# A change to a kernel

A Trainium2 kernel in raw Bass for eight cores. Each change is traced through the code before it is run; then its result is given, and at the end why.

## The inputs

From the reference program:

~~~python
kernel_name = 'mk_dlrm_tower_d1_rec_r8_9a5cf5'
~~~

The reference program's inputs, by name, type and shape, before any split over the cores:

~~~text
dense_ctx: float32 [512, 16]
ids: int32 [512, 48]
tbl_0: float32 [125000, 32]
tbl_1: float32 [1250, 32]
tbl_2: float32 [1000, 32]
tbl_3: float32 [1000, 32]
tbl_4: float32 [125000, 32]
tbl_5: float32 [1250, 32]
tbl_6: float32 [1250, 32]
tbl_7: float32 [1250, 32]
tbl_8: float32 [1250, 32]
tbl_9: float32 [12500, 32]
tbl_10: float32 [1000, 32]
tbl_11: float32 [1250, 32]
tbl_12: float32 [1250, 32]
tbl_13: float32 [1250, 32]
tbl_14: float32 [1000, 32]
tbl_15: float32 [12500, 32]
tbl_16: float32 [12500, 32]
tbl_17: float32 [125000, 32]
tbl_18: float32 [1000, 32]
tbl_19: float32 [12500, 32]
tbl_20: float32 [125000, 32]
tbl_21: float32 [125000, 32]
tbl_22: float32 [12500, 32]
tbl_23: float32 [1250, 32]
tbl_24: float32 [1000, 32]
tbl_25: float32 [1000, 32]
tbl_26: float32 [1000, 32]
tbl_27: float32 [12500, 32]
tbl_28: float32 [1000, 32]
tbl_29: float32 [12500, 32]
tbl_30: float32 [1250, 32]
tbl_31: float32 [125000, 32]
tbl_32: float32 [1250, 32]
tbl_33: float32 [12500, 32]
tbl_34: float32 [1250, 32]
tbl_35: float32 [1000, 32]
tbl_36: float32 [1250, 32]
tbl_37: float32 [12500, 32]
tbl_38: float32 [1250, 32]
tbl_39: float32 [1250, 32]
tbl_40: float32 [1000, 32]
tbl_41: float32 [1000, 32]
tbl_42: float32 [12500, 32]
tbl_43: float32 [1000, 32]
tbl_44: float32 [12500, 32]
tbl_45: float32 [1000, 32]
tbl_46: float32 [1250, 32]
tbl_47: float32 [1000, 32]
W_top1: float32 [208, 512]
b_top1: float32 [512]
W_top2: float32 [512, 256]
b_top2: float32 [256]
W_top3: float32 [256, 1]
L0_rec_W0: float32 [2304, 128]
L0_rec_b0: float32 [128]
L0_rec_W1: float32 [3072, 128]
L0_rec_b1: float32 [128]
~~~

## The kernel

This version passes the check below. Parts that the changes do not touch are left out, as marked.

~~~python
from collections import namedtuple
from contextlib import ExitStack
import numpy as np
import concourse.bass as bass
from concourse import mybir
F32 = mybir.dt.float32
F32R = mybir.dt.float32r
F16 = mybir.dt.float16
I32 = mybir.dt.int32
ALU = mybir.AluOpType
ACT = mybir.ActivationFunctionType
AX_X = mybir.AxisListType.X
CORES = 8
NF, K = 48, 32
BATCH = 512 // CORES
C0, HID = 128, 64
N = 512
TB = N // K
TILES = BATCH // TB
NB = 6
NG = 16
NJ1 = HID // NG
NFB = NF // NB
HALF = N // 2
N1, N2, ND = 512, 256, 16
M1, M2 = N1 // 128, N2 // 128
N_BIAS = 2 + M1 + 2 * M2
O_ROW = 64
LANES0 = O_ROW + NF
X0_ROWS = [slice(0, O_ROW), slice(O_ROW, LANES0)]
GATHERS0 = TB // 2
QUARTER = HALF // 2
FPG = 128 // TB
GATHERS = NF // FPG
IDS = GATHERS0 + (TILES - 1) * GATHERS
XLO = 64
XROWS = XLO + NF
COVER = [
# ... lines 39 to 54 left out
]
NI0 = (NB, 4)
CH0, CH1 = sum(NI0), NB * NJ1
SEL_A1, SEL_A0, SEL_B = 0, NJ1, NJ1 + 2
NSEL = SEL_B + NB
W1_LOADS = [slice(0, 1), slice(1, 2), slice(2, NJ1)]
W_LOTS = [[slice(0, NB), slice(NB, CH0)], [slice(NB * j, NB * (j + 1)) for j in range(NJ1)]]
B_PARTS = [(0, 3), (3, NB)]
WARM_UP = 11
Step = namedtuple("Step", "q layer tile j half D P F")
def make_steps():
    plan = [
        (0, 0, 0, 0, 2, 0, 4), (0, 0, 1, 0, 2, 0, 2), (0, 0, 0, 1, 0, 3, 3), (0, 0, 1, 1, 0, 2, 2),
        (1, 0, 0, 0, 0, 3, 3), (1, 0, 1, 0, 0, 3, 3), (1, 0, 0, 1, 0, 3, 3), (1, 0, 1, 1, 0, 3, 3),
    ]
    layer_1 = [
        [None, None, (1, 3, 2), (1, 3, 2)],
        [(1, 3, 2), (1, 3, 2), (2, 3, 1), (1, 3, 2)],
        [(0, 4, 2), (1, 4, 1), (2, 3, 1), (0, 4, 2)],
        [(0, 4, 2), (1, 4, 1), (2, 3, 1), (2, 2, 2)],
    ]
    layer_0 = [(1, 3, 2), (1, 2, 1)]
    plan += [(0, 1, j, None, *layer_0[j]) for j in range(2)]
    plan += [(1, 0, j, None, *layer_1[0][j]) for j in range(2, NJ1)]
    for t in range(1, TILES):
        if t < TILES - 1:
            plan += [(0, t + 1, j, None, *layer_0[j]) for j in range(2)]
        plan += [(1, t, j, None, *layer_1[t][j]) for j in range(NJ1)]
    return [Step(q, *p) for q, p in enumerate(plan)]
STEPS = make_steps()
# ... lines 85 to 87 left out
D_MOST, P_MOST, F_MOST = 2, 4, 2
DEPTH = 3
B_SLOTS = 3
GATHERS_FIRST = 3
GATHER_AFTER = (2, 3, 3, 6, 8, 9, 10, 11, 12)
assert GATHERS_FIRST + len(GATHER_AFTER) == (TILES - 2) * GATHERS
SPLIT_LOTS = [[slice(lot.start, lot.stop - min(s.F for s in STEPS if (s.layer, s.j) == (layer, j)))
               for j, lot in enumerate(lots)] for layer, lots in enumerate(W_LOTS)]
def find(layer, tile, j, half=None):
    return next(s for s in STEPS if (s.layer, s.tile, s.j) == (layer, tile, j) and s.half in (None, half))
def before(kind, q):
    return sum({"D": s.D, "P": s.P, "F": s.F}[kind] for s in STEPS[:max(q, 0)])
def steps_with(kind, q):
    return sum({"D": s.D, "P": s.P}[kind] > 0 for s in STEPS[:max(q + 1, 0)])
def lots_of(count):
    return [slice(i, min(i + 2, count)) for i in range(0, count, 2)]
def product_lots(s):
    return lots_of(s.P) if s.P == P_MOST else [slice(0, s.P)]
def cols(s):
    return (0, N) if s.half is None else (s.half * HALF, HALF)
def closes(s):
    return s.j == (NJ1 - 1 if s.layer else len(NI0) - 1)
A_DEPTH = 3
MAKE = {s.q: (s.q - A_DEPTH, 0) for s in STEPS}
# ... lines 112 to 122 left out
SPLIT_K_IN = {t: find(0, t, 1).q + 3 for t in range(1, TILES)}
SPLIT_X_AFTER = {t: (find(1, 0, 0, 0) if t == 1 else STEPS[find(0, t, 0).q - 3]) for t in range(1, TILES)}
def pair_lanes():
    rows = np.full((2, CH0, 128), -1)
    done = set()
    for j in range(2):
        for i in range(NI0[j]):
            for big_f in range(len(COVER)):
                for lane, g in enumerate(COVER[big_f][j]):
# ... lines 132 to 136 left out
                    if f != g:
                        rows[1, NB * j + i, NFB * lane + big_f] = g * NF + f
    assert len(done) == NF * (NF + 1) // 2
    return rows
def selections():
    a0 = np.zeros((128, 2, 128), np.float32)
    a1 = np.zeros((128, NJ1, 128), np.float32)
    b = np.zeros((128, NB, 128), np.float32)
    for lane in range(128):
        big_g, big_f = divmod(lane, NFB)
        for j in range(2):
            g = COVER[big_f][j][big_g]
            a0[[g, XLO + g], j, lane] = 1
        for j in range(NJ1):
            a1[[NJ1 * big_g + j, HID + NJ1 * big_g + j], j, lane] = 1
        for i in range(NB):
            b[[NB * big_f + i, O_ROW + NB * big_f + i], i, lane] = 1
    return np.concatenate([a1, a0, b], axis=1).reshape(128, -1).astype(np.float16)
def tower_kernel(nc, tables, ids, select, w0_pairs, bias_w1, dense_t, wt1, wt2, y):
    with ExitStack() as ctx:
        def sb(name, shape, dt):
            return ctx.enter_context(nc.sbuf_tensor(name, shape, dt))
        def bank(name):
            return ctx.enter_context(nc.psum_tensor(name, [128, N], F32))
        def sem(name):
            return ctx.enter_context(nc.semaphore(name))
        ids_and_bases = sb("ids_and_bases", [128, 2, IDS], I32)
        rows = sb("rows", [128, IDS], I32)
        x0 = sb("x0", [128, HALF], F32)
        gathered = sb("gathered", [128, TILES - 1, GATHERS * K], F32)
        x_raw = sb("x_raw", [NF, 2, N], F32)
        x_dram = [nc.dram_tensor(f"x_{t}", (GATHERS, FPG, TB, K), F32, kind="Internal").ap() for t in range(TILES)]
        x_stack = sb("x_stack", [128, 2, N], F32R)
        k_stack = sb("k_stack", [128, 2, N], F32R)
        sel = sb("sel", [128, SEL_B, 128], F32R)
        B = sb("B", [128, B_SLOTS, NB, N], F32)
        at = (nc.sbuf_base + 31) // 32 * 32
        c_p = sb("c_p", [128, DEPTH, P_MOST * N], F32)
        lo_p = nc.alloc_sbuf_tensor_at("lo_p", [128, DEPTH, P_MOST * N], F32R, offset=at)
        c_f = sb("c_f", [128, DEPTH, F_MOST * N], F32)
        hi_p = sb("hi_p", [128, DEPTH, P_MOST * N], F32R)
# ... lines 178 to 192 left out
        h2 = sb("h2", [128, M2, BATCH], F32)
        y_sb = sb("y_sb", [1, BATCH], F32)
        flat_p = c_p[:].rearrange("p a n -> p (a n)")
        sel_raw = flat_p[:, 0:NSEL * 64].bitcast(F16).rearrange("p (s l) -> p s l", s=NSEL)
        pairs_raw = flat_p[:, NSEL * 64:NSEL * 64 + 2 * CH0 * C0].rearrange("p (h s l) -> p h s l", h=2, s=CH0)
        x0_parts = hi_p[:, 0, 0:4 * HALF].rearrange("p (t h n) -> p t h n", t=2, h=2)
        sel_b0 = hi_p[:, 0, 4 * HALF:4 * HALF + NB * 128].rearrange("p (s l) -> p s l", s=NB)
        z0 = [bank("z0_even"), bank("z0_odd")]
        z1 = bank("z1")
        A = [bank(f"A_{i}") for i in range(A_DEPTH)]
        c_d = [bank("c_d_even"), bank("c_d_odd")]
        b_banks = [A[2], z0[1], z1]
        last = STEPS[-1].q
# ... lines 206 to 208 left out
        def sums_of(s):
            c, n = cols(s)
            if s.layer and s.tile == TILES - 1:
                return [(z[:, 0:HALF], slice(half * HALF, (half + 1) * HALF)) for half, z in enumerate((z0[1], z0[0]))]
            if s.layer:
                return [(z1[:, c:c + n], slice(0, n))]
            return [(z0[s.half if s.tile == 0 else (s.tile + 1) % 2][:, c:c + n], slice(0, n))]
        def part(buffer, s, count, depth=DEPTH):
            n = cols(s)[1]
            return buffer[:, s.q % depth, 0:count * n].rearrange("p (c n) -> p c n", n=n)
        ids_in = sem("ids_in")
        sel_in = sem("sel_in")
# ... lines 221 to 224 left out
        rows_ready = sem("rows_ready")
        x0_in = [sem(f"x0_in_{half}") for half in range(2)]
        x0_hi = sem("x0_hi")
        x0_lo = sem("x0_lo")
        b0_psum = sem("b0_psum")
        b0_ready = sem("b0_ready")
        gather_done = [sem(f"gather_done_{t}") for t in range(TILES)]
        x_hi = sem("x_hi")
# ... lines 233 to 237 left out
        x0_zeroed = sem("x0_zeroed")
        sel_b0_ready = sem("sel_b0_ready")
        sel_ready = sem("sel_ready")
# ... lines 241 to 243 left out
        A_ready = sem("A_ready")
        prod_d = sem("prod_d")
        prod_p = sem("prod_p")
        prod_f = sem("prod_f")
# ... lines 248 to 268 left out
        block = ctx.enter_context(nc.Block())
        def relus_before(tile, half=None):
            return (half or 0) if tile == 0 else tile + 1
        def wait_summed(eng, s):
            assert s.P or s.D
            if s.P:
                eng.wait_ge(used_p, steps_with("P", s.q))
            else:
                eng.wait_ge(used_d, steps_with("D", s.q))
        def wait_f_free(eng, s):
            if s.q >= DEPTH:
                eng.wait_ge(used_f, s.q - DEPTH + 1)
        def wait_d_free(eng, s):
            if steps_with("D", s.q - DEPTH):
                eng.wait_ge(used_d, steps_with("D", s.q - DEPTH))
        def wait_p_free(eng, s):
            if steps_with("P", s.q - DEPTH):
                eng.wait_ge(used_p, steps_with("P", s.q - DEPTH))
        @block.sync
        def _(sp):
            sp.dma_start(ids_and_bases[:], ids.rearrange("p (h i) -> p h i", h=2)).then_inc(ids_in, 16)
            sp.dma_start(sel_raw, select.rearrange("p (s l) -> p s l", s=NSEL)).then_inc(sel_in, 16)
            sp.dma_start(pairs_raw, w0_pairs.rearrange("p (h s l) -> p h s l", h=2, s=CH0)).then_inc(w0_in, 16)
            for n, lot in enumerate(W1_LOADS):
                if n:
                    sp.wait_ge(x0_in[n - 1], 16 * (GATHERS0 // 2))
                here = slice(N_BIAS + lot.start * NB * C0 if n else 0, N_BIAS + lot.stop * NB * C0)
                sp.dma_start(bias_and_w1[:, here], bias_w1[:, here]).then_inc(w1_in[n], 16)
            def send_x(t):
                sp.wait_ge(gather_done[t], 16 * GATHERS)
                sp.dma_start(x_dram[t].rearrange("j f b k -> (f b) j k"),
                             gathered[:, t - 1, :].rearrange("p (j k) -> p j k", k=K)).then_inc(x_raw_out[t], 16)
            def load_raw(t):
                sp.wait_ge(x_raw_out[t], 16)
                if t >= 3:
                    sp.wait_ge(x_lo, t - 2)
                sp.dma_start(x_raw[:, t % 2, :], x_dram[t].rearrange("j f b k -> (j f) (b k)")).then_inc(x_in[t], 16)
            def load_B(t, p):
                lo, hi = B_PARTS[p]
                if t >= B_SLOTS:
                    sp.wait_ge(prod_f, find(1, t - B_SLOTS, NJ1 - 1).q + 1)
                sp.dma_start(B[:, t % B_SLOTS, lo:hi, :], x_dram[t].rearrange("j f b k -> (j f) (b k)")
                             .rearrange("(o F i) n -> o F i n", i=NB, o=1)[:, :, lo:hi, :]
                             .to_broadcast([NG, NFB, hi - lo, N])).then_inc(B_in[t][p], 16)
            def place(t):
                send_x(t)
                load_raw(t)
                load_B(t, 0)
                load_B(t, 1)
            place(1)
            sp.wait_ge(zeroed, 2)
            sp.dma_start(s0[0:ND, :], dense_t).then_inc(dense_in, 16)
            sp.dma_start(wt2_sb[:], wt2.rearrange("(c p) n -> p c n", p=128)).then_inc(mlp_in, 16)
            for t in range(2, TILES):
                place(t)
            sp.wait_ge(used_f, find(0, TILES - 1, 1).q + 1)
            sp.dma_start(wt1_sb, wt1.rearrange("(c p) n -> p c n", p=128)).then_inc(mlp_in, 16)
            sp.wait_ge(y_ready, 1)
            sp.dma_start(y, y_sb[:]).then_inc(y_out, 16)
            sp.wait_ge(y_out, 16)
        @block.gpsimd
        def _(pool):
            pool.memset(x0_parts[0:O_ROW, :, :, QUARTER:].bitcast(F32), 0.0).then_inc(x0_zeroed, 1)
            pool.wait_ge(x0_zeroed, 1)
            pool.memset(x0_parts[O_ROW:, :, :, 0:QUARTER].bitcast(F32), 0.0).then_inc(x0_zeroed, 1)
            pool.wait_ge(x0_zeroed, 2)
            pool.wait_ge(ids_in, 16)
            pool.tensor_tensor(rows[:], ids_and_bases[:, 0, :], ids_and_bases[:, 1, :], ALU.add).then_inc(rows_ready, 1)
            pool.wait_ge(rows_ready, 1)
            for g in range(GATHERS0):
                pool.indirect_dma_start(x0[0:LANES0, g * K:(g + 1) * K], None, tables,
                                        bass.IndirectOffsetOnAxis(rows[0:LANES0, g:g + 1], 0)
                                        ).then_inc(x0_in[g // (GATHERS0 // 2)], 16)
            def gather(t, j):
                at = GATHERS0 + (t - 1) * GATHERS + j
                pool.indirect_dma_start(gathered[:, t - 1, j * K:(j + 1) * K], None, tables,
                                        bass.IndirectOffsetOnAxis(rows[:, at:at + 1], 0)
                                        ).then_inc(gather_done[t], 16)
            def lo_parts(s):
                for lot in lots_of(s.P):
                    pool.wait_ge(hi_p_ready, before("P", s.q) + lot.stop)
                    pool.tensor_tensor(part(lo_p, s, s.P)[:, lot, :], part(c_p, s, s.P)[:, lot, :],
                                       part(hi_p, s, s.P)[:, lot, :].bitcast(F32),
                                       ALU.subtract).then_inc(lo_p_ready, lot.stop - lot.start)
            def split_x(t):
                pool.wait_ge(lo_p_ready, before("P", SPLIT_X_AFTER[t].q + 1))
                pool.wait_ge(x_hi, t)
                pool.tensor_tensor(x_stack[XLO:XROWS, t % 2, :], x_raw[:, t % 2, :],
                                   x_stack[0:NF, t % 2, :].bitcast(F32), ALU.subtract).then_inc(x_lo, 1)
                pool.wait_ge(x_lo, t)
            for j in range(GATHERS):
                gather(1, j)
            later = [(t, j) for t in range(2, TILES) for j in range(GATHERS)]
            for _ in range(GATHERS_FIRST):
                gather(*later.pop(0))
            for s in STEPS:
                if s.P:
                    lo_parts(s)
                for t in SPLIT_X_AFTER:
                    if s == SPLIT_X_AFTER[t]:
                        split_x(t)
                for _ in range(GATHER_AFTER.count(s.q)):
                    gather(*later.pop(0))
        @block.scalar
        def _(act):
            act.wait_ge(sel_in, 16)
            act.activation(sel[:], sel_raw[:, 0:SEL_B], ACT.Copy).then_inc(sel_ready, 1)
            def hi_weights(layer, j):
                lot = SPLIT_LOTS[layer][j]
                if layer:
                    act.wait_ge(w1_in[min(j, len(W1_LOADS) - 1)], 16)
                else:
                    act.wait_ge(w0_summed, j + 1)
                act.activation(w_hi[layer][:, lot, :], w_full[layer][:, lot, :],
                               ACT.Copy).then_inc(w_hi_ready[layer], 1)
            def x0_hi_part(half):
                act.wait_ge(x0_in[half], 16 * (GATHERS0 // 2))
                for e, rows_of in enumerate(X0_ROWS):
                    act.activation(x0_parts[rows_of, half, 0, e * QUARTER:(e + 1) * QUARTER],
                                   x0[rows_of, half * QUARTER:(half + 1) * QUARTER], ACT.Copy).then_inc(x0_hi, 1)
            def copy_b0(half):
                for pair in range(NB // 2):
                    n = half * (NB // 2) + pair
                    act.wait_ge(b0_psum, n + 1)
                    act.activation(B[:, 0, 2 * pair:2 * pair + 2, half * HALF:(half + 1) * HALF],
                                   b_banks[n % 3][:].rearrange("p (i n) -> p i n", i=2), ACT.Copy).then_inc(b0_ready, 1)
            def split_x(t):
                act.wait_ge(x_in[t], 16)
                act.wait_ge(zeroed, 1)
                if t >= 3:
                    act.wait_ge(A_ready, find(0, t - 2, 1).q + 1)
                act.activation(x_stack[0:NF, t % 2, :], x_raw[:, t % 2, :], ACT.Copy).then_inc(x_hi, 1)
            def hi_parts_d(s):
                n = cols(s)[1]
                if s.D:
                    wait_d_free(act, s)
                for d in range(s.D):
                    g = before("D", s.q) + d
                    act.wait_ge(prod_d, g + 1)
                    act.activation(part(hi_d, s, s.D)[:, d, :], c_d[g % 2][:, 0:n], ACT.Copy).then_inc(hi_d_ready, 1)
            def hi_parts_p(s):
                if s.q == DEPTH:
                    act.wait_ge(A_ready, find(0, 0, 1, 1).q + 1)
                wait_p_free(act, s)
                for lot in lots_of(s.P):
                    made = next(made for made in product_lots(s) if made.stop >= lot.stop)
                    act.wait_ge(prod_p, before("P", s.q) + made.stop)
                    act.activation(part(hi_p, s, s.P)[:, lot, :], part(c_p, s, s.P)[:, lot, :],
                                   ACT.Copy).then_inc(hi_p_ready, lot.stop - lot.start)
            def relu_0(t, half=None):
                last = find(0, t, len(NI0) - 1, half)
                c, n = cols(last)
                wait_summed(act, last)
                if t >= 2:
                    act.wait_ge(A_ready, find(1, t - 2, NJ1 - 1).q + 1)
                z = sums_of(last)[0][0]
                act.activation(k_stack[0:HID, t % 2, c:c + n], z[0:HID], ACT.Relu,
                               bias=biases[0:HID, 0:1]).then_inc(k_hi, 1)
                act.wait_ge(k_hi, relus_before(t, half) + 1)
                act.activation(z, z, ACT.Relu, bias=biases[:, 0:1]).then_inc(relu0, 1)
            def relu_1(t, half=None):
                if half == 0:
                    act.wait_ge(half_summed, 1)
                else:
                    wait_summed(act, find(1, t, NJ1 - 1))
                if t:
                    act.wait_ge(sum1, t)
                sums, at = sums_of(find(1, t, NJ1 - 1))[half or 0]
                act.activation(r1[:, at], sums, ACT.Relu, bias=biases[:, 1:2]).then_inc(relu1, 1)
            hi_weights(0, 0)
            hi_weights(0, 1)
            x0_hi_part(0)
            hi_weights(1, 0)
            copy_b0(0)
            x0_hi_part(1)
            def after(s):
                if s == find(0, 0, 0, 0):
                    hi_weights(1, 1)
                    copy_b0(1)
                if s == find(0, 0, 1, 0):
                    hi_weights(1, 2)
                if s == find(0, 0, 0, 1):
                    relu_0(0, 0)
                if s == find(0, 0, 1, 1):
                    hi_weights(1, 3)
                if s == find(1, 0, 0, 0):
                    relu_0(0, 1)
                for t in range(TILES - 1):
                    if s.q == RELU_1_AFTER[t]:
                        relu_1(t)
# ... lines 459 to 479 left out
            act.wait_ge(y_psum, 1)
            act.activation(y_sb[:], y_bank[0:1, 0:BATCH], ACT.Copy).then_inc(y_ready, 1)
        @block.vector
        def _(dve):
            dve.memset(x_stack[32:64].bitcast(F32), 0.0).then_inc(zeroed, 1)
            dve.memset(s0[0:HID, :], 0.0).then_inc(zeroed, 1)
            def sum_w0(j):
                lot = W_LOTS[0][j]
                dve.wait_ge(w0_in, 16)
                dve.tensor_tensor(w_full[0][:, lot, :], pairs_raw[:, 0, lot, :], pairs_raw[:, 1, lot, :],
                                  ALU.add).then_inc(w0_summed, 1)
            def lo_weights(layer, j):
                lot = SPLIT_LOTS[layer][j]
                if not layer:
                    dve.wait_ge(w0_summed, j + 1)
                dve.wait_ge(w_hi_ready[layer], j + 1)
                dve.tensor_tensor(w_lo[layer][:, lot, :], w_full[layer][:, lot, :], w_hi[layer][:, lot, :].bitcast(F32),
                                  ALU.subtract).then_inc(w_lo_ready[layer], 1)
            def x0_lo_part(half):
                for e, rows_of in enumerate(X0_ROWS):
                    dve.wait_ge(x0_hi, 2 * half + e + 1)
                    here = slice(e * QUARTER, (e + 1) * QUARTER)
                    dve.tensor_tensor(x0_parts[rows_of, half, 1, here],
                                      x0[rows_of, half * QUARTER:(half + 1) * QUARTER],
                                      x0_parts[rows_of, half, 0, here].bitcast(F32), ALU.subtract).then_inc(x0_lo, 1)
            def wait_B(s, upto):
                if s.tile == 0:
                    dve.wait_ge(b0_ready, (s.half or 0) * (NB // 2) + (upto + 1) // 2 if s.layer == 0 else NB)
                    return
                for p, (lo, hi) in enumerate(B_PARTS):
                    if upto > lo:
                        dve.wait_ge(B_in[s.tile][p], 16)
            def products(s):
                c, n = cols(s)
                dve.wait_ge(A_ready, s.q + 1)
                a = A[s.q % A_DEPTH][:, 0:n]
                wide = a.rearrange("p (o n) -> p o n", o=1)
                for d in range(s.D):
                    g = before("D", s.q) + d
                    wait_B(s, s.P + d + 1)
                    if g >= 2:
                        dve.wait_ge(lo_d_ready, g - 1)
                    dve.tensor_tensor(c_d[g % 2][:, 0:n], B[:, s.tile % B_SLOTS, s.P + d, c:c + n], a,
                                      ALU.mult).then_inc(prod_d, 1)
                if s.P:
                    wait_B(s, s.P)
                    wait_p_free(dve, s)
                    for lot in product_lots(s):
                        count = lot.stop - lot.start
                        dve.tensor_tensor(part(c_p, s, s.P)[:, lot, :], B[:, s.tile % B_SLOTS, lot, c:c + n],
                                          wide.to_broadcast([128, count, n]), ALU.mult).then_inc(prod_p, count)
                for t in SPLIT_K_IN:
                    if s.q == SPLIT_K_IN[t]:
                        split_k(t)
                wait_B(s, s.D + s.P + s.F)
                wait_f_free(dve, s)
                dve.tensor_tensor(part(c_f, s, s.F), B[:, s.tile % B_SLOTS, s.D + s.P:s.D + s.P + s.F, c:c + n],
                                  wide.to_broadcast([128, s.F, n]), ALU.mult).then_inc(prod_f, 1)
            def lo_parts_d(s):
                n = cols(s)[1]
                if s.D:
                    wait_d_free(dve, s)
                for d in range(s.D):
                    g = before("D", s.q) + d
                    dve.wait_ge(hi_d_ready, g + 1)
                    dve.tensor_tensor(part(lo_d, s, s.D)[:, d, :], c_d[g % 2][:, 0:n],
                                      part(hi_d, s, s.D)[:, d, :].bitcast(F32), ALU.subtract).then_inc(lo_d_ready, 1)
            def split_k(t, half=None):
                last = find(0, t, len(NI0) - 1, half)
                c, n = cols(last)
                dve.wait_ge(relu0, relus_before(t, half) + 1)
                dve.tensor_tensor(k_stack[HID:, t % 2, c:c + n], sums_of(last)[0][0][0:HID],
                                  k_stack[0:HID, t % 2, c:c + n].bitcast(F32),
                                  ALU.subtract).then_inc(k_lo, 1)
            def sum_0(t, half=None):
                last = find(0, t, len(NI0) - 1, half)
                c, n = cols(last)
                dve.wait_ge(relu0, relus_before(t, half) + 1)
                dve.tensor_reduce(s0[HID:, t * TB + c // K:t * TB + (c + n) // K],
                                  sums_of(last)[0][0][HID:].rearrange("p (b k) -> p b k", k=K),
                                  AX_X, ALU.add).then_inc(sum0, 1)
            def sum_1(t, half=None):
                first, n = (0, N) if half is None else (half * HALF, HALF)
                dve.wait_ge(relu1, t + (half or 0) + 1)
                dve.tensor_reduce(s1[:, t * TB + first // K:t * TB + (first + n) // K],
                                  r1[:, first:first + n].rearrange("p (b k) -> p b k", k=K),
                                  AX_X, ALU.add).then_inc(sum1, 1)
            dve.wait_ge(sel_in, 16)
            dve.tensor_copy(sel_b0, sel_raw[:, SEL_B:]).then_inc(sel_b0_ready, 1)
            sum_w0(0)
            sum_w0(1)
            lo_weights(0, 0)
            lo_weights(0, 1)
            x0_lo_part(0)
            lo_weights(1, 0)
            def after(s):
                if s == find(0, 0, 1, 1):
                    split_k(0, 0)
                    sum_0(0, 0)
                    lo_weights(1, 2)
                if s == find(1, 0, 1, 0):
                    split_k(0, 1)
                    lo_weights(1, 3)
                if s == find(1, 0, 0, 1):
                    sum_0(0, 1)
                for t in range(TILES - 1):
                    if s.q == RELU_1_AFTER[t] + 1:
                        sum_1(t)
                if s.layer and s.j == 0 and 0 < s.tile < TILES - 1:
                    sum_0(s.tile)
                if s.q == SPLIT_K_IN[TILES - 1]:
                    sum_0(TILES - 1)
            for s in STEPS:
                products(s)
                if s == STEPS[0]:
                    x0_lo_part(1)
                if s == STEPS[1]:
                    lo_weights(1, 1)
                lo_parts_d(s)
# ... lines 599 to 608 left out
                              ALU.add, ALU.max).then_inc(h2_ready[1], 1)
        @block.tensor
        def _(pe):
            def from_x0(out, which, half):
                matrix = sel[0:LANES0, which, :] if which < SEL_B else sel_b0[0:LANES0, which - SEL_B, :]
                for h in range(2):
                    last = pe.matmul(out, matrix, x0_parts[0:LANES0, half, h, :], start=h == 0, stop=h == 1)
                return last
            def make_A(s):
                if s.q >= A_DEPTH:
                    pe.wait_ge(prod_f, s.q - A_DEPTH + 1)
                out = A[s.q % A_DEPTH]
                c, n = cols(s)
                if s.layer:
                    pe.wait_ge(k_lo, relus_before(s.tile, s.half if s.tile == 0 and s.half is not None else 1) + 1)
                    pe.matmul(out[:, 0:n], sel[:, SEL_A1 + s.j, :], k_stack[:, s.tile % 2, c:c + n],
                              start=True, stop=True).then_inc(A_ready, 1)
                elif s.tile == 0:
                    pe.wait_ge(x0_lo, 2 * s.half + 2)
                    from_x0(out[:, 0:n], SEL_A0 + s.j, s.half).then_inc(A_ready, 1)
                else:
                    pe.wait_ge(x_lo, s.tile)
                    pe.matmul(out[:], sel[0:XROWS, SEL_A0 + s.j, :], x_stack[0:XROWS, s.tile % 2, :],
                              start=True, stop=True).then_inc(A_ready, 1)
            def make_b0(half, pairs):
                pe.wait_ge(x0_lo, 2 * half + 2)
                for pair in pairs:
                    n = half * (NB // 2) + pair
                    if n >= 3:
                        pe.wait_ge(b0_ready, n - 2)
                    for i in range(2):
                        last = from_x0(b_banks[n % 3][:, i * HALF:(i + 1) * HALF], SEL_B + 2 * pair + i, half)
                    last.then_inc(b0_psum, 1)
            def chunks(s, between):
                w_of, hi_of, lo_of = w_full[s.layer], w_hi[s.layer], w_lo[s.layer]
                opens = s.j == 0 and not (s.layer and s.half == 1)
                rounds = [[sums] for sums in sums_of(s)] if s == STEPS[-1] else [sums_of(s)]
                def add(sums, weight, products, start=False, stop=False):
                    for z, at in sums:
                        last = pe.matmul(z, weight, products[:, at], start=start, stop=stop)
                    return last
                for sums in rounds:
                    used_up = sums is rounds[-1]
                    pe.wait_ge(prod_f, s.q + 1)
                    for f in range(s.F):
                        last = add(sums, w_of[:, NB * s.j + s.D + s.P + f, :], part(c_f, s, s.F)[:, f, :],
                                   start=opens and f == 0)
                        if used_up and f == s.F - 1:
                            last.then_inc(used_f, 1)
                        between()
                    pe.wait_ge(w_lo_ready[s.layer], s.j + 1)
                    for first, count, hi, lo, ready, n_before, used in (
                            (s.P, s.D, hi_d, lo_d, lo_d_ready, before("D", s.q), used_d),
                            (0, s.P, hi_p, lo_p, lo_p_ready, before("P", s.q), used_p)):
                        for i in range(count):
                            pe.wait_ge(ready, n_before + i + 1)
                            w = NB * s.j + first + i
                            ends = i == count - 1
                            add(sums, hi_of[:, w, :], part(hi, s, count)[:, i, :])
                            add(sums, hi_of[:, w, :], part(lo, s, count)[:, i, :])
                            last = add(sums, lo_of[:, w, :], part(hi, s, count)[:, i, :],
                                       stop=closes(s) and ends and (first == 0 or not s.P))
                            if ends and used_up:
                                last.then_inc(used, 1)
                            between()
                    if not used_up:
                        last.then_inc(half_summed, 1)
            def h1_of_s0(m):
                pe.matmul(h1_banks[m][:, 0:BATCH], wt1_sb[:, 0, m * 128:(m + 1) * 128], s0[:], start=True, stop=False)
            def start_mlp():
                pe.wait_ge(sum0, relus_before(TILES))
                pe.wait_ge(zeroed, 2)
                pe.wait_ge(dense_in, 16)
                pe.wait_ge(mlp_in, 16 * 2)
                pe.wait_ge(relu0, relus_before(TILES))
                pe.wait_ge(relu1, TILES - 1)
                pe.wait_ge(prod_f, len(STEPS) - 1)
                for m in range(M1 - 1):
                    h1_of_s0(m)
            pe.wait_ge(sel_ready, 1)
            for _ in range(WARM_UP):
                pe.matmul(A[0][:], sel[:, 0, :], sel[:, 0:N // 128, :].rearrange("p s l -> p (s l)"),
                          start=True, stop=True)
            pe.wait_ge(sel_b0_ready, 1)
            pe.wait_ge(x0_zeroed, 2)
            make_b0(0, [0])
            make_A(STEPS[0])
            make_b0(0, range(1, NB // 2))
            make_A(STEPS[1])
            for s in STEPS:
                if s.layer == 0 and s.j == 0:
                    if s.tile:
                        held = 1 if s.tile == 1 else relus_before(s.tile - 1)
                        pe.wait_ge(k_lo, held)
                        pe.wait_ge(sum0, held)
                    elif s.half:
                        pe.wait_ge(b0_ready, NB)
                if s.layer and s.j == 0 and s.half != 1:
                    if s.tile == 0:
                        pe.wait_ge(b0_ready, NB)
                    elif s.tile < TILES - 1:
                        pe.wait_ge(relu1, s.tile)
# ... lines 711 to 713 left out
                done = [0]
                def between():
                    if (s.q, done[0]) == (0, 1):
                        make_b0(1, range(NB // 2))
                    if (s.q, done[0]) == (0, 2):
                        pe.wait_ge(b0_ready, NB // 2 + 1)
                        make_A(STEPS[2])
                    for target in STEPS:
                        if target.q >= A_DEPTH and MAKE[target.q] == (s.q, done[0]):
                            make_A(target)
                    done[0] += 1
# ... lines 725 to 730 left out
            for m in range(M1):
                pe.matmul(h1_banks[m][:, 0:BATCH], wt1_sb[:, 1, m * 128:(m + 1) * 128], s1[:], start=False,
                          stop=True).then_inc(h1_psum, 1)
            pe.wait_ge(lo_d_ready, before("D", len(STEPS)))
            pe.wait_ge(prod_f, len(STEPS))
            for c in range(M1):
                pe.wait_ge(h1_ready[c % 2], c // 2 + 1)
                for m in range(M2):
                    last = pe.matmul(h2_banks[m][:, 0:BATCH], wt2_sb[:, c, m * 128:(m + 1) * 128], h1[:, c, :],
                                     start=c == 0, stop=c == M1 - 1)
                    if c == M1 - 1:
                        last.then_inc(h2_psum, 1)
            for m in range(M2):
                pe.wait_ge(h2_ready[m], 1)
                last = pe.matmul(y_bank[0:1, 0:BATCH], wt3_sb[:, m:m + 1], h2[:, m, :], start=m == 0, stop=m == M2 - 1)
            last.then_inc(y_psum, 1)
def kernel(**inputs):
    import concourse.bacc as _bacc
# ... lines 749 to 752 left out
    def by_lane(a):
        quarters = a[:TB].reshape(2, 2, GATHERS0 // 2, NF).transpose(1, 3, 0, 2).reshape(2, NF, GATHERS0)
        fill = O_ROW - NF
        first = np.concatenate([quarters[0], quarters[0, :fill], quarters[1], quarters[1, :fill]])
        rest = a[TB:].reshape(TILES - 1, TB, GATHERS, FPG).transpose(3, 1, 0, 2).reshape(128, -1)
        return np.concatenate([first, rest], axis=1)
# ... lines 759 to 781 left out
    for core in range(CORES):
# ... lines 783 to 787 left out
    for name, a in {**arrays, **per_core[0]}.items():
        args[name] = nc.dram_tensor(name, a.shape, mybir.dt.from_np(a.dtype), kind="ExternalInput").ap()
    args["y"] = nc.dram_tensor("y", (BATCH, 1), F32, kind="ExternalOutput").ap().rearrange("b o -> o b")
# ... lines 791 to 794 left out
~~~

## The check

Each version is built for the chip and then run in the instruction-level simulator with its race detector on. The run must end, and the outputs must be finite and agree with the reference within bounds. A version can fail by a data race, a semaphore race, a deadlock, NaN or inf, wrong values, a read of memory that it has not written, or a refusal by the build. The simulator fills memory that was never written with NaN and refuses most reads of bytes that still belong to an earlier tile. The race detector takes semaphore waits and drains, with what follows from them, as order. Queue order serves between TensorE's matmuls and transposes, except in the row-tile case below; on another engine it does not order a compute instruction's write after an earlier compute instruction's read, whatever the distance. It also counts as data races, when nothing orders them, two engines on one PSUM bank and 32-partition quadrant, reads included; two matmuls from different row tiles of one tiling mode into one bank and quadrant; and two Pool instructions in which different Q7 cores both read or both write the same 16 partitions, the cores being counted from each operand's start partition. A wait on an engine's compute instruction covers its earlier compute instructions. Most reads of SBUF or PSUM bytes last written under another tensor's name are refused, padding included.

## Change 1, to the kernel above

~~~diff
--- before.py
+++ after.py
@@ -56,11 +56,14 @@
 NI0 = (NB, 4)
 CH0, CH1 = sum(NI0), NB * NJ1
 SEL_A1, SEL_A0, SEL_B = 0, NJ1, NJ1 + 2
-NSEL = SEL_B + NB
+RAW_A0 = NJ1 * NG
+RAW_B = RAW_A0 + 2 * 128
+RAW = RAW_B + NB * NFB
 W1_LOADS = [slice(0, 1), slice(1, 2), slice(2, NJ1)]
 W_LOTS = [[slice(0, NB), slice(NB, CH0)], [slice(NB * j, NB * (j + 1)) for j in range(NJ1)]]
 B_PARTS = [(0, 3), (3, NB)]
-WARM_UP = 11
+WARM_UP = 14
+B0_PAIRS = (1, 2, 0)
 Step = namedtuple("Step", "q layer tile j half D P F")
 def make_steps():
     plan = [
@@ -140,18 +143,20 @@
     return rows
 def selections():
     a0 = np.zeros((128, 2, 128), np.float32)
-    a1 = np.zeros((128, NJ1, 128), np.float32)
-    b = np.zeros((128, NB, 128), np.float32)
+    a1 = np.zeros((128, NJ1, NG), np.float32)
+    b = np.zeros((128, NB, NFB), np.float32)
     for lane in range(128):
         big_g, big_f = divmod(lane, NFB)
         for j in range(2):
             g = COVER[big_f][j][big_g]
             a0[[g, XLO + g], j, lane] = 1
+    for big_g in range(NG):
         for j in range(NJ1):
-            a1[[NJ1 * big_g + j, HID + NJ1 * big_g + j], j, lane] = 1
+            a1[[NJ1 * big_g + j, HID + NJ1 * big_g + j], j, big_g] = 1
+    for big_f in range(NFB):
         for i in range(NB):
-            b[[NB * big_f + i, O_ROW + NB * big_f + i], i, lane] = 1
-    return np.concatenate([a1, a0, b], axis=1).reshape(128, -1).astype(np.float16)
+            b[[NB * big_f + i, O_ROW + NB * big_f + i], i, big_f] = 1
+    return np.concatenate([part.reshape(128, -1) for part in (a1, a0, b)], axis=1).astype(np.float16)
 def tower_kernel(nc, tables, ids, select, w0_pairs, bias_w1, dense_t, wt1, wt2, y):
     with ExitStack() as ctx:
         def sb(name, shape, dt):
@@ -193,10 +198,10 @@
         h2 = sb("h2", [128, M2, BATCH], F32)
         y_sb = sb("y_sb", [1, BATCH], F32)
         flat_p = c_p[:].rearrange("p a n -> p (a n)")
-        sel_raw = flat_p[:, 0:NSEL * 64].bitcast(F16).rearrange("p (s l) -> p s l", s=NSEL)
-        pairs_raw = flat_p[:, NSEL * 64:NSEL * 64 + 2 * CH0 * C0].rearrange("p (h s l) -> p h s l", h=2, s=CH0)
-        x0_parts = hi_p[:, 0, 0:4 * HALF].rearrange("p (t h n) -> p t h n", t=2, h=2)
-        sel_b0 = hi_p[:, 0, 4 * HALF:4 * HALF + NB * 128].rearrange("p (s l) -> p s l", s=NB)
+        sel_raw = flat_p[:, 0:RAW // 2].bitcast(F16)
+        pairs_raw = flat_p[:, RAW // 2:RAW // 2 + 2 * CH0 * C0].rearrange("p (h s l) -> p h s l", h=2, s=CH0)
+        x0_parts = hi_p[:, 0, 0:2 * HALF].rearrange("p (h n) -> p h n", h=2)
+        sel_b0 = hi_p[:, 0, 2 * HALF:2 * HALF + NB * 128].rearrange("p (s l) -> p s l", s=NB)
         z0 = [bank("z0_even"), bank("z0_odd")]
         z1 = bank("z1")
         A = [bank(f"A_{i}") for i in range(A_DEPTH)]
@@ -287,7 +292,7 @@
         @block.sync
         def _(sp):
             sp.dma_start(ids_and_bases[:], ids.rearrange("p (h i) -> p h i", h=2)).then_inc(ids_in, 16)
-            sp.dma_start(sel_raw, select.rearrange("p (s l) -> p s l", s=NSEL)).then_inc(sel_in, 16)
+            sp.dma_start(sel_raw, select).then_inc(sel_in, 16)
             sp.dma_start(pairs_raw, w0_pairs.rearrange("p (h s l) -> p h s l", h=2, s=CH0)).then_inc(w0_in, 16)
             for n, lot in enumerate(W1_LOADS):
                 if n:
@@ -306,7 +311,7 @@
             def load_B(t, p):
                 lo, hi = B_PARTS[p]
                 if t >= B_SLOTS:
-                    sp.wait_ge(prod_f, find(1, t - B_SLOTS, NJ1 - 1).q + 1)
+                    sp.wait_ge(prod_f, before("F", find(1, t - B_SLOTS, NJ1 - 1).q + 1))
                 sp.dma_start(B[:, t % B_SLOTS, lo:hi, :], x_dram[t].rearrange("j f b k -> (j f) (b k)")
                              .rearrange("(o F i) n -> o F i n", i=NB, o=1)[:, :, lo:hi, :]
                              .to_broadcast([NG, NFB, hi - lo, N])).then_inc(B_in[t][p], 16)
@@ -328,9 +333,9 @@
             sp.wait_ge(y_out, 16)
         @block.gpsimd
         def _(pool):
-            pool.memset(x0_parts[0:O_ROW, :, :, QUARTER:].bitcast(F32), 0.0).then_inc(x0_zeroed, 1)
+            pool.memset(x0_parts[0:O_ROW, :, QUARTER:].bitcast(F32), 0.0).then_inc(x0_zeroed, 1)
             pool.wait_ge(x0_zeroed, 1)
-            pool.memset(x0_parts[O_ROW:, :, :, 0:QUARTER].bitcast(F32), 0.0).then_inc(x0_zeroed, 1)
+            pool.memset(x0_parts[O_ROW:, :, 0:QUARTER].bitcast(F32), 0.0).then_inc(x0_zeroed, 1)
             pool.wait_ge(x0_zeroed, 2)
             pool.wait_ge(ids_in, 16)
             pool.tensor_tensor(rows[:], ids_and_bases[:, 0, :], ids_and_bases[:, 1, :], ALU.add).then_inc(rows_ready, 1)
@@ -372,7 +377,11 @@
         @block.scalar
         def _(act):
             act.wait_ge(sel_in, 16)
-            act.activation(sel[:], sel_raw[:, 0:SEL_B], ACT.Copy).then_inc(sel_ready, 1)
+            act.activation(sel[:, SEL_A1:SEL_A0, :].rearrange("p j (g f) -> p (j g) f", f=NFB),
+                           sel_raw[:, 0:RAW_A0].rearrange("p (c o) -> p c o", o=1)
+                           .to_broadcast([128, RAW_A0, NFB]), ACT.Copy).then_inc(sel_ready, 1)
+            act.activation(sel[:, SEL_A0:SEL_B, :], sel_raw[:, RAW_A0:RAW_B].rearrange("p (s l) -> p s l", s=2),
+                           ACT.Copy).then_inc(sel_ready, 1)
             def hi_weights(layer, j):
                 lot = SPLIT_LOTS[layer][j]
                 if layer:
@@ -381,14 +390,14 @@
                     act.wait_ge(w0_summed, j + 1)
                 act.activation(w_hi[layer][:, lot, :], w_full[layer][:, lot, :],
                                ACT.Copy).then_inc(w_hi_ready[layer], 1)
-            def x0_hi_part(half):
-                act.wait_ge(x0_in[half], 16 * (GATHERS0 // 2))
+            def x0_hi_part():
+                act.wait_ge(x0_in[1], 16 * (GATHERS0 // 2))
                 for e, rows_of in enumerate(X0_ROWS):
-                    act.activation(x0_parts[rows_of, half, 0, e * QUARTER:(e + 1) * QUARTER],
-                                   x0[rows_of, half * QUARTER:(half + 1) * QUARTER], ACT.Copy).then_inc(x0_hi, 1)
+                    act.activation(x0_parts[rows_of, 0, e * QUARTER:(e + 1) * QUARTER], x0[rows_of, QUARTER:HALF],
+                                   ACT.Copy).then_inc(x0_hi, 1)
             def copy_b0(half):
-                for pair in range(NB // 2):
-                    n = half * (NB // 2) + pair
+                for place, pair in enumerate(B0_PAIRS):
+                    n = half * (NB // 2) + place
                     act.wait_ge(b0_psum, n + 1)
                     act.activation(B[:, 0, 2 * pair:2 * pair + 2, half * HALF:(half + 1) * HALF],
                                    b_banks[n % 3][:].rearrange("p (i n) -> p i n", i=2), ACT.Copy).then_inc(b0_ready, 1)
@@ -437,10 +446,9 @@
                 act.activation(r1[:, at], sums, ACT.Relu, bias=biases[:, 1:2]).then_inc(relu1, 1)
             hi_weights(0, 0)
             hi_weights(0, 1)
-            x0_hi_part(0)
             hi_weights(1, 0)
             copy_b0(0)
-            x0_hi_part(1)
+            x0_hi_part()
             def after(s):
                 if s == find(0, 0, 0, 0):
                     hi_weights(1, 1)
@@ -495,16 +503,15 @@
                 dve.wait_ge(w_hi_ready[layer], j + 1)
                 dve.tensor_tensor(w_lo[layer][:, lot, :], w_full[layer][:, lot, :], w_hi[layer][:, lot, :].bitcast(F32),
                                   ALU.subtract).then_inc(w_lo_ready[layer], 1)
-            def x0_lo_part(half):
+            def x0_lo_part():
                 for e, rows_of in enumerate(X0_ROWS):
-                    dve.wait_ge(x0_hi, 2 * half + e + 1)
+                    dve.wait_ge(x0_hi, e + 1)
                     here = slice(e * QUARTER, (e + 1) * QUARTER)
-                    dve.tensor_tensor(x0_parts[rows_of, half, 1, here],
-                                      x0[rows_of, half * QUARTER:(half + 1) * QUARTER],
-                                      x0_parts[rows_of, half, 0, here].bitcast(F32), ALU.subtract).then_inc(x0_lo, 1)
+                    dve.tensor_tensor(x0_parts[rows_of, 1, here], x0[rows_of, QUARTER:HALF],
+                                      x0_parts[rows_of, 0, here].bitcast(F32), ALU.subtract).then_inc(x0_lo, 1)
             def wait_B(s, upto):
                 if s.tile == 0:
-                    dve.wait_ge(b0_ready, (s.half or 0) * (NB // 2) + (upto + 1) // 2 if s.layer == 0 else NB)
+                    dve.wait_ge(b0_ready, NB if s.layer else ((s.half or 0) + 1) * (NB // 2))
                     return
                 for p, (lo, hi) in enumerate(B_PARTS):
                     if upto > lo:
@@ -514,6 +521,13 @@
                 dve.wait_ge(A_ready, s.q + 1)
                 a = A[s.q % A_DEPTH][:, 0:n]
                 wide = a.rearrange("p (o n) -> p o n", o=1)
+                if s == STEPS[0]:
+                    for place, lot in enumerate(lots_of(s.F)):
+                        dve.wait_ge(b0_ready, place + 1)
+                        dve.tensor_tensor(part(c_f, s, s.F)[:, lot, :],
+                                          B[:, 0, s.D + lot.start:s.D + lot.stop, c:c + n],
+                                          wide.to_broadcast([128, lot.stop - lot.start, n]),
+                                          ALU.mult).then_inc(prod_f, lot.stop - lot.start)
                 for d in range(s.D):
                     g = before("D", s.q) + d
                     wait_B(s, s.P + d + 1)
@@ -531,10 +545,12 @@
                 for t in SPLIT_K_IN:
                     if s.q == SPLIT_K_IN[t]:
                         split_k(t)
+                if s == STEPS[0]:
+                    return
                 wait_B(s, s.D + s.P + s.F)
                 wait_f_free(dve, s)
                 dve.tensor_tensor(part(c_f, s, s.F), B[:, s.tile % B_SLOTS, s.D + s.P:s.D + s.P + s.F, c:c + n],
-                                  wide.to_broadcast([128, s.F, n]), ALU.mult).then_inc(prod_f, 1)
+                                  wide.to_broadcast([128, s.F, n]), ALU.mult).then_inc(prod_f, s.F)
             def lo_parts_d(s):
                 n = cols(s)[1]
                 if s.D:
@@ -565,12 +581,13 @@
                                   r1[:, first:first + n].rearrange("p (b k) -> p b k", k=K),
                                   AX_X, ALU.add).then_inc(sum1, 1)
             dve.wait_ge(sel_in, 16)
-            dve.tensor_copy(sel_b0, sel_raw[:, SEL_B:]).then_inc(sel_b0_ready, 1)
+            dve.tensor_copy(sel_b0.rearrange("p s (g f) -> p s g f", f=NFB),
+                            sel_raw[:, RAW_B:].rearrange("p (s o f) -> p s o f", s=NB, o=1)
+                            .to_broadcast([128, NB, NG, NFB])).then_inc(sel_b0_ready, 1)
             sum_w0(0)
             sum_w0(1)
             lo_weights(0, 0)
             lo_weights(0, 1)
-            x0_lo_part(0)
             lo_weights(1, 0)
             def after(s):
                 if s == find(0, 0, 1, 1):
@@ -592,7 +609,7 @@
             for s in STEPS:
                 products(s)
                 if s == STEPS[0]:
-                    x0_lo_part(1)
+                    x0_lo_part()
                 if s == STEPS[1]:
                     lo_weights(1, 1)
                 lo_parts_d(s)
@@ -610,13 +627,27 @@
         @block.tensor
         def _(pe):
             def from_x0(out, which, half):
-                matrix = sel[0:LANES0, which, :] if which < SEL_B else sel_b0[0:LANES0, which - SEL_B, :]
+                def matrix(rows_of):
+                    return sel[rows_of, which, :] if which < SEL_B else sel_b0[rows_of, which - SEL_B, :]
+                if half == 0:
+                    for e, row in enumerate((0, O_ROW)):
+                        rows_of = slice(row, row + NF)
+                        last = pe.matmul(out[:, e * QUARTER:(e + 1) * QUARTER], matrix(rows_of).bitcast(F32),
+                                         x0[rows_of, 0:QUARTER], start=True, stop=True)
+                    return last
                 for h in range(2):
-                    last = pe.matmul(out, matrix, x0_parts[0:LANES0, half, h, :], start=h == 0, stop=h == 1)
+                    last = pe.matmul(out, matrix(slice(0, LANES0)), x0_parts[0:LANES0, h, :], start=h == 0, stop=h == 1)
                 return last
+            def wait_x0(half):
+                if half == 0:
+                    pe.wait_ge(x0_in[0], 16 * (GATHERS0 // 2))
+                else:
+                    pe.wait_ge(x0_lo, 2)
             def make_A(s):
                 if s.q >= A_DEPTH:
-                    pe.wait_ge(prod_f, s.q - A_DEPTH + 1)
+                    pe.wait_ge(prod_f, before("F", s.q - A_DEPTH + 1))
+                if s.q == A_DEPTH:
+                    pe.wait_ge(prod_d, STEPS[0].D)
                 out = A[s.q % A_DEPTH]
                 c, n = cols(s)
                 if s.layer:
@@ -624,16 +655,16 @@
                     pe.matmul(out[:, 0:n], sel[:, SEL_A1 + s.j, :], k_stack[:, s.tile % 2, c:c + n],
                               start=True, stop=True).then_inc(A_ready, 1)
                 elif s.tile == 0:
-                    pe.wait_ge(x0_lo, 2 * s.half + 2)
+                    wait_x0(s.half)
                     from_x0(out[:, 0:n], SEL_A0 + s.j, s.half).then_inc(A_ready, 1)
                 else:
                     pe.wait_ge(x_lo, s.tile)
                     pe.matmul(out[:], sel[0:XROWS, SEL_A0 + s.j, :], x_stack[0:XROWS, s.tile % 2, :],
                               start=True, stop=True).then_inc(A_ready, 1)
             def make_b0(half, pairs):
-                pe.wait_ge(x0_lo, 2 * half + 2)
+                wait_x0(half)
                 for pair in pairs:
-                    n = half * (NB // 2) + pair
+                    n = half * (NB // 2) + B0_PAIRS.index(pair)
                     if n >= 3:
                         pe.wait_ge(b0_ready, n - 2)
                     for i in range(2):
@@ -649,8 +680,9 @@
                     return last
                 for sums in rounds:
                     used_up = sums is rounds[-1]
-                    pe.wait_ge(prod_f, s.q + 1)
                     for f in range(s.F):
+                        made = lots_of(s.F)[f // 2].stop if s == STEPS[0] else s.F
+                        pe.wait_ge(prod_f, before("F", s.q) + made)
                         last = add(sums, w_of[:, NB * s.j + s.D + s.P + f, :], part(c_f, s, s.F)[:, f, :],
                                    start=opens and f == 0)
                         if used_up and f == s.F - 1:
@@ -682,18 +714,18 @@
                 pe.wait_ge(mlp_in, 16 * 2)
                 pe.wait_ge(relu0, relus_before(TILES))
                 pe.wait_ge(relu1, TILES - 1)
-                pe.wait_ge(prod_f, len(STEPS) - 1)
+                pe.wait_ge(prod_f, before("F", len(STEPS) - 1))
                 for m in range(M1 - 1):
                     h1_of_s0(m)
             pe.wait_ge(sel_ready, 1)
             for _ in range(WARM_UP):
                 pe.matmul(A[0][:], sel[:, 0, :], sel[:, 0:N // 128, :].rearrange("p s l -> p (s l)"),
                           start=True, stop=True)
+            pe.wait_ge(sel_ready, 2)
             pe.wait_ge(sel_b0_ready, 1)
             pe.wait_ge(x0_zeroed, 2)
-            make_b0(0, [0])
             make_A(STEPS[0])
-            make_b0(0, range(1, NB // 2))
+            make_b0(0, B0_PAIRS)
             make_A(STEPS[1])
             for s in STEPS:
                 if s.layer == 0 and s.j == 0:
@@ -714,7 +746,7 @@
                 done = [0]
                 def between():
                     if (s.q, done[0]) == (0, 1):
-                        make_b0(1, range(NB // 2))
+                        make_b0(1, B0_PAIRS)
                     if (s.q, done[0]) == (0, 2):
                         pe.wait_ge(b0_ready, NB // 2 + 1)
                         make_A(STEPS[2])
@@ -732,7 +764,7 @@
                 pe.matmul(h1_banks[m][:, 0:BATCH], wt1_sb[:, 1, m * 128:(m + 1) * 128], s1[:], start=False,
                           stop=True).then_inc(h1_psum, 1)
             pe.wait_ge(lo_d_ready, before("D", len(STEPS)))
-            pe.wait_ge(prod_f, len(STEPS))
+            pe.wait_ge(prod_f, before("F", len(STEPS)))
             for c in range(M1):
                 pe.wait_ge(h1_ready[c % 2], c // 2 + 1)
                 for m in range(M2):
~~~

### Trace

1. The hunks, in order.
- Constants: `NSEL` becomes `RAW_A0`, `RAW_B`, `RAW`; `WARM_UP` 14; `B0_PAIRS = (1, 2, 0)`.
- `selections`: a1 and b are stored compactly, 16 and 8 wide.
- Views: `sel_raw`, `pairs_raw`, `x0_parts` (one half only), `sel_b0` move in `c_p` and `hi_p`.
- SP: the select load; `load_B` counts `prod_f` in F products.
- Pool: memsets lose one dimension.
- ACT: two expansions into `sel`, `sel_ready` reaches 2; `x0_hi_part` handles half 1 only; `copy_b0` follows `B0_PAIRS`.
- DVE: `x0_lo_part` handles half 1 only; `wait_B`; step 0 makes F products before D products; `prod_f` increments by counts; `sel_b0` is expanded by broadcast.
- PE: `from_x0` for half 0 becomes two matmuls on rows 0:48 and 64:112; `wait_x0`; `make_A` waits; `chunks` waits; b0 order; warm-up order.

2. Sizes. NG=16, NFB=8, NJ1=4. `RAW_A0`=64, `RAW_B`=320, `RAW`=368. The host gives 64+256+48=368 fp16 columns, and `flat_p[:, 0:184].bitcast(F16)` holds 368. `pairs_raw` runs from 184 for 2·10·128=2560 to 2744, below 6144. The load shape agrees.

3. Does the expansion give the same matrix? `sel[:, 0:4]` viewed as (64, 8) takes column c repeated 8 times; lane = 8·big_g + big_f, so lane takes a1[j, big_g]. `sel_b0` viewed as (6, 16, 8) repeats the 8 big_f values over 16 groups. Both match the old layout. The operands are SBUF, at most four dimensions including partitions, with the broadcast on the source.

4. Are the bytes under the views safe from later products? `c_p` slot 0 is first written at q=3 (P=2, 512 words), over `sel_raw` and part of `pairs_raw`. ACT's reads are before `sel_ready` 2, on which PE waits before `make_A(STEPS[0])`, and `products` waits on `A_ready`. DVE's copy is covered by `sel_b0_ready` through the same chain, and `w0_summed` is waited on by ACT and, in `lo_weights`, by DVE. In `hi_p`, `x0_parts` fills 0:512 and `sel_b0` 512:1280; ACT's q=3 write waits for `A_ready` 4, after the half-1 uses on the PE queue. No stale write there.

5. Step 0 counts. F=4, D=2, P=0. `lots_of(4)` gives 0:2 and 2:4, reading B indices 2:4 and 4:6, which are pairs 1 and 2. `copy_b0` places pair 1 first, pair 2 second, pair 0 third, so `b0_ready` 1 and 2 suffice. D products need `wait_B`: (0+1)·3 = 3, covering pair 0. `prod_f` goes 2, 4; `chunks` waits 2, 2, 4, 4. The next step adds F=2, to 6, and `before("F", 1) + 2` is 6. Middle and last steps wait for exactly the cumulative F.

6. Reuse of A[0] by q=3: `before("F", 1)`=4 no longer covers the D products, which now come after F. The added `pe.wait_ge(prod_d, STEPS[0].D)` waits for 2. For q=4 onward, F is again last in DVE order, so `prod_f` covers the reads.

7. Is there a cycle around half 1? PE may wait for `x0_lo` 2 inside step 0. DVE calls `x0_lo_part()` after `products(STEPS[0])`, which needs only `A_ready` 1 and `b0_ready` 3. ACT runs `copy_b0(0)`, needing `b0_psum` 3, issued before the loop, and then `x0_hi_part()` needing `x0_in[1]`. Nothing in that chain waits on PE's step 0. The override lines for `MAKE` are left out and not judged.

8. Who writes the data of the new half-0 reads? `x0[rows_of, 0:QUARTER]` is columns 0:128, written by gathers 0 to 3 over rows 0:112. `x0_in[0]` ≥ 64 is those four gathers' full count, and only they increment it. Rows 48:64 are not read. Both operands are fp32 through `.bitcast(F32)`, with 0/1 weights and 128 columns.

9. What do the two new matmuls do to the array? For `make_A(STEPS[0])`, out = `A[0][:, 0:256]`. Trip e=0: stationary and moving from partitions 0:48, output `out[:, 0:128]`. Trip e=1: stationary and moving from partitions 64:112, output `out[:, 128:256]`. Before, each matmul used 112 rows, which needs the full 128-row tile. Forty-eight rows fit a 64-row tile; the second must sit at row 64, and the first sits at row 0. These are two row tiles of one 64-row mode.

10. Which banks? Both outputs span all 128 PSUM partitions of the single 2 KiB bank A[0], with bytes 0:512 and 512:1024. The columns are disjoint, but the Trainium skill's PSUM page says that different row tiles may not write one bank and quadrant at the same time, software has to synchronise them, and a collision there raised an error or left wrong sums.

11. Does anything order the two? In the loop
`last = pe.matmul(out[:, e * QUARTER:(e + 1) * QUARTER], matrix(rows_of).bitcast(F32), ...)`
there is no increment on e=0 and no wait before e=1; only the returned `last` gets `.then_inc(A_ready, 1)`. Queue order is not accepted across row tiles. The pair is unordered on all four quadrants of A[0].

12. The same loop runs in `make_b0(0, B0_PAIRS)`: for i=0, 1 it writes four matmuls into one b bank, alternating rows 0 and 64, with the increment only after the fourth. For n=0 that is A[2], then z0[1], then z1. `make_A(STEPS[1])` repeats it in A[1]. Half 1 keeps the 112-row form and does not meet the rule.

13. Could the preceding wait help? `wait_x0(0)` orders the gathers before both matmuls and says nothing between them. `x0_zeroed` and `sel_ready` are also before both. The zero-region clearing by the second `start=True` does no harm, since neither output accumulates later.

14. Weighing: layouts, counts, reuse of A[0] and progress close. The unclosed place is `from_x0` with half 0, first met in `make_A(STEPS[0])`, on every schedule, since no semaphore stands between the two row tiles. The remaining doubt is whether a 48-row operand at partition 0 is taken as a 64-row tile. The forecast is a data race between two TensorE writes into bank A[0].

Verdict before the run: it fails with a data race (chance of passing: 14 in 100).

### Result

The version failed with a data race.

~~~text
PsumBankConflict: PSUM bank conflict (core 0): PE WRITE(A_0) and the earlier PE WRITE(A_0) both use PSUM bank 3, partitions 0-31, and nothing orders them: the earlier instruction is PE instruction #15 and engine PE is only synchronized with PE instructions through #0. PSUM collision: two Tensor Engine matmuls from different row tiles (stationary operands at SBUF partitions 0 and 64, tiling mode 64x128) write the same PSUM bank quadrant (partitions 0-127 and 0-127) without ordering. The PE array runs different row tiles of one tiling mode concurrently; on trn2 this is NRT error 1004 (PSUM_COLLISION) at 4 or more fp32 columns per matmul and silently wrong sums at 1-2 columns.
Prior Instruction I-1010 :  PE Matmult wait:S[x0_in_0]>=64 out=[dt.float32@A_0_set:[[512, 128], [1, 128]]] in=[dt.float32@x0_set:[[256, 48], [1, 128]], dt.float32@sel_set+512:[[768, 48], [1, 128]]] start_tensor_calc=True stop_tensor_calc=True tile_size=(64, 128) tile_position=(0, 0) 
Current Instruction I-1011 :  PE Matmult out=[dt.float32@A_0_set+128:[[512, 128], [1, 128]]] in=[dt.float32@x0_set+16384:[[256, 48], [1, 128]], dt.float32@sel_set+49664:[[768, 48], [1, 128]]] start_tensor_calc=True stop_tensor_calc=True tile_size=(64, 128) tile_position=(64, 0)  update:S[A_ready]++1
~~~

## Trying a fix

Steps 9 to 12 found it. The message's I-1010 is trip e=0 in `make_A(STEPS[0])` (48 rows from partition 0, tile_position (0, 0)). I-1011 is e=1, from partition 64. Both write A_0, bank 3. The repair needs a completed wait at each change of row tile per bank, also in `make_b0`.

~~~diff
--- before.py
+++ after.py
@@ -232,4 +232,5 @@
         x0_hi = sem("x0_hi")
         x0_lo = sem("x0_lo")
+        x0_turn = sem("x0_turn")
         b0_psum = sem("b0_psum")
         b0_ready = sem("b0_ready")
@@ -627,15 +628,23 @@
         @block.tensor
         def _(pe):
-            def from_x0(out, which, half):
-                def matrix(rows_of):
+            turns = [0]
+            def from_x0(targets, half):
+                def matrix(rows_of, which):
                     return sel[rows_of, which, :] if which < SEL_B else sel_b0[rows_of, which - SEL_B, :]
                 if half == 0:
                     for e, row in enumerate((0, O_ROW)):
                         rows_of = slice(row, row + NF)
-                        last = pe.matmul(out[:, e * QUARTER:(e + 1) * QUARTER], matrix(rows_of).bitcast(F32),
-                                         x0[rows_of, 0:QUARTER], start=True, stop=True)
+                        if e:
+                            last.then_inc(x0_turn, 1)
+                            turns[0] += 1
+                            pe.wait_ge(x0_turn, turns[0])
+                        for out, which in targets:
+                            last = pe.matmul(out[:, e * QUARTER:(e + 1) * QUARTER], matrix(rows_of, which).bitcast(F32),
+                                             x0[rows_of, 0:QUARTER], start=True, stop=True)
                     return last
-                for h in range(2):
-                    last = pe.matmul(out, matrix(slice(0, LANES0)), x0_parts[0:LANES0, h, :], start=h == 0, stop=h == 1)
+                for out, which in targets:
+                    for h in range(2):
+                        last = pe.matmul(out, matrix(slice(0, LANES0), which), x0_parts[0:LANES0, h, :],
+                                         start=h == 0, stop=h == 1)
                 return last
             def wait_x0(half):
@@ -657,5 +666,5 @@
                 elif s.tile == 0:
                     wait_x0(s.half)
-                    from_x0(out[:, 0:n], SEL_A0 + s.j, s.half).then_inc(A_ready, 1)
+                    from_x0([(out[:, 0:n], SEL_A0 + s.j)], s.half).then_inc(A_ready, 1)
                 else:
                     pe.wait_ge(x_lo, s.tile)
@@ -668,6 +677,6 @@
                     if n >= 3:
                         pe.wait_ge(b0_ready, n - 2)
-                    for i in range(2):
-                        last = from_x0(b_banks[n % 3][:, i * HALF:(i + 1) * HALF], SEL_B + 2 * pair + i, half)
+                    last = from_x0([(b_banks[n % 3][:, i * HALF:(i + 1) * HALF], SEL_B + 2 * pair + i)
+                                    for i in range(2)], half)
                     last.then_inc(b0_psum, 1)
             def chunks(s, between):
~~~

Each half-0 bank now gets all its row-0 matmuls first, one increment of `x0_turn`, a wait for it, then its row-64 matmuls. Five banks give five turns, and only PE raises the count, so no uncounted increment precedes a wait and no other engine can block it. Writes within one row tile keep queue order. The remaining risks are a second fault in the reordered products or counts, or in left-out lines, that the early stop hid. Chance of passing: 82 in 100.

The patched version passed the check.

The pass confirms that a semaphore wait between the row-0 and row-64 matmuls satisfies the check in all five half-0 banks; no chip ran the patched version. The patch cures the fault and keeps the direct fp32 reads of `x0`. It gives up the overlap of the two row tiles within each bank. Half 1 keeps its matmuls and needs no mending. The changed matmul order in `make_b0` was not tested alone.

## Why change 1 failed

The rule is in the message and on the Trainium skill's PSUM page: different row tiles may not write one bank and quadrant at the same time, and software has to synchronise them. Before the change a single row span, `x0_parts[0:LANES0, half, h, :]`, protected these lines, because both matmuls used the same rows. A chip would be harmed too: the page measured error 1004 at 4 or more fp32 columns per matmul, and these write 128.

The trace in hindsight. The forecast before the run was right, by the right cause. Steps 9 to 11 decided it and hold.

Step 4 also holds when recounted: the plan's q=3 entry is `(0, 0, 1, 1, 0, 2, 2)`, so P=2 on 256 columns writes 512 words into slot 0; steps 0 and 1 have P=0, and `STEPS[2]` writes slot 2. Step 1's "two expansions" is loose, since the second ACT write copies a0 at its full width. Step 8 is loose too: only the selection matrix is made fp32 by `.bitcast(F32)`, since `x0` is declared `F32`.

The first result settles the doubt left in step 14: a 48-row operand at partition 0 is taken as a 64-row tile. The failing run stopped before it reached the same fault that step 12 found in the b banks and A[1]; the patched version orders those pairs as well. Step 7 set aside the left-out `MAKE` lines, and the patched version's pass shows no deadlock from them.

To carry over. When two matmuls write one PSUM bank and quadrant, check whether they run as different row tiles of one tiling mode, as the pieces of a matmul split by contraction rows can. If they do, a semaphore wait or a drain, or what follows from one, must order them; disjoint columns and TensorE queue order do not suffice.
